# A change to a kernel

A Trainium2 kernel in raw Bass. Each change is traced through the code before it is run; then its result is given, and at the end why.

## The inputs

From the reference program:

~~~python
kernel_name = 'mk_decoder_postln_d1_seqx_r4_506d6e'
~~~

The reference program's inputs, by name, type and shape:

~~~text
x: float32 [32, 128, 256]
ctx_1024: float32 [32, 128, 256]
L0_attn_W_xproj: float32 [96, 256]
L0_attn_W_dt: float32 [256, 64]
L0_attn_b_dt: float32 [256]
L0_attn_A_log: float32 [256, 16]
L0_xattn_Wq: float32 [256, 256]
L0_xattn_Wk: float32 [256, 256]
L0_xattn_Wv: float32 [256, 256]
L0_xattn_Wo: float32 [256, 256]
L0_xattn_ln_gamma: float32 [256]
L0_xattn_ln_beta: float32 [256]
L0_ffn_Wg: float32 [256, 8]
L0_ffn_W1: float32 [8, 256, 1024]
L0_ffn_b1: float32 [8, 1024]
L0_ffn_W2: float32 [8, 1024, 256]
L0_ffn_b2: float32 [8, 256]
~~~

## The kernel

This version passes the check below. Parts that the changes do not touch are left out, as marked.

~~~python
from contextlib import ExitStack
import numpy as np
import concourse.bass as bass
from concourse import mybir
F32 = mybir.dt.float32
BF16 = mybir.dt.bfloat16
F32R = mybir.dt.float32r
I32 = mybir.dt.int32
ALU = mybir.AluOpType
ACT = mybir.ActivationFunctionType
AX = mybir.AxisListType
ds = bass.ds
P = 128
BATCH, SEQ, D = 32, 128, 256
T = BATCH * SEQ
KH = D // P
NT = T // P
NS, R = 16, 64
HEADS, DK = 16, 16
EXPERTS, FF = 8, 1024
TOPK = min(max(int(T * 2 / EXPERTS), 1), T)
EPS = 1e-5
ROW = D + EXPERTS
GB = 4
GT = GB * SEQ
# ... lines 26 to 31 stand in the diff
    dve.tensor_tensor(part[:, 0, :], even, odd, ALU.add)
    dve.tensor_tensor(part[:, 1, :], even, odd, ALU.subtract)
    dve.tensor_tensor(part[:, 2, :], stats[:, :, 2], stats[:, :, 5], ALU.add).then_inc(done, 1)
    dve.wait_ge(done, 3 * before + 1)
    dve.tensor_scalar(mean[:], part[:, 0, :], 0.5, None, ALU.mult)
    dve.scalar_tensor_tensor(part[:, 3, :], part[:, 1, :], 0.25, part[:, 1, :], ALU.mult, ALU.mult).then_inc(done, 1)
    dve.wait_ge(done, 3 * before + 2)
    dve.scalar_tensor_tensor(var[:], part[:, 2, :], 1.0 / D, part[:, 3, :], ALU.mult, ALU.add).then_inc(done, 1)
class Scope:
# ... lines 41 to 43 left out
    def sb(self, name, shape, dt=F32):
        return self.ctx.enter_context(self.nc.sbuf_tensor(f"{self.tag}_{name}", shape, dt))
    def ps(self, name, shape, dt=F32):
        return self.ctx.enter_context(self.nc.psum_tensor(f"{self.tag}_{name}_ps", shape, dt))
# ... lines 48 to 68 stand in the diff
        z_log = s.sb("z_log", [P, KH, GT])
# ... lines 70 to 77 stand in the diff
        stats = s.sb("stats", [P, GB, 6])
        moment = s.sb("moment", [P, GB, 2])
        scaled = s.sb("scaled", [P, GB])
        shift = s.sb("shift", [P, GB])
        zero = s.sb("zero", [P, GB])
# ... lines 83 to 90 stand in the diff
        proj_loaded = s.sem("proj_loaded")
        const_loaded = s.sem("const_loaded")
        x_loaded = [s.sem(f"x_loaded{i}") for i in range(2)]
        zeroed = s.sem("zeroed")
# ... lines 95 to 103 stand in the diff
        z_log_ready = s.sem("z_log_ready")
# ... lines 105 to 115 stand in the diff
        y_started = s.sem("y_started")
        y_copied = s.sem("y_copied")
# ... lines 118 to 121 left out
        scaled_ready = s.sem("scaled_ready")
        shift_ready = s.sem("shift_ready")
# ... lines 124 to 130 stand in the diff
                sp.dma_start(w_proj[:], w_proj_dram).then_inc(proj_loaded, 16)
                sp.dma_start(w_bc[:], w_bc_dram).then_inc(proj_loaded, 16)
                sp.dma_start(xT[0][:], xT_dram[:, :, 0:GT]).then_inc(x_loaded[0], 16)
# ... lines 134 to 149 stand in the diff
                    g = 2 * i + par
                    pe.wait_ge(x_loaded[par], 16 * (i + 1))
# ... lines 152 to 181 stand in the diff
                        last = pe.matmul(y_ps[k][:], ident[0][:], hc[:, n % RING, k, :], start=False, stop=(n == NS - 1))
                    last.then_inc(hc_summed, 1)
                def start_y(i, par):
# ... lines 185 to 188 left out
                    last.then_inc(y_started, 1)
                def turn(g):
# ... lines 191 to 193 left out
                    for j in range(GB):
                        for k in range(KH):
                            c = (j % 2) * D + k * P
                            last = pe.transpose(m_ps[j // 2][:, c:c + P], yT[:, k, j * P:(j + 1) * P], ident[0][:])
                    last.then_inc(turned, 1)
# ... lines 199 to 226 stand in the diff
                with pe.Fori(0, GROUPS // 2 - 1) as i:
                    group(i, 0)
# ... lines 229 to 236 stand in the diff
                    for k in range(KH):
                        c = (j % 2) * D + k * P
                        last = pe.transpose(m_ps[j // 2][:, c:c + P], yT[:, k, j * P:(j + 1) * P], ident[0][:])
                last.then_inc(turned, 1)
# ... lines 241 to 254 stand in the diff
                        act.wait_ge(z_log_ready, g)
                        act.wait_ge(delta_ready, g)
                    for k in range(KH):
                        act.activation(z_abs[:, k, :], m_ps[k][:], ACT.Abs, bias=b_dt[:, k:k + 1]).then_inc(z_abs_ready, 1)
                        act.activation(z_pos[:, k, :], m_ps[k][:], ACT.Relu, bias=b_dt[:, k:k + 1]).then_inc(z_pos_ready, 1)
# ... lines 260 to 262 left out
                def softplus_log(g, first=False):
                    act.wait_ge(z_exp_ready, g + 1)
# ... lines 265 to 277 stand in the diff
                def inv_std(g):
                    act.wait_ge(mv_ready, g + 1)
# ... lines 280 to 283 left out
                def normalise(g):
                    act.wait_ge(shift_ready, g + 1)
                    for j in range(GB):
                        last = act.activation(x1[:, ds(GB * g + j, 1), :].rearrange("p o d -> p (o d)"),
# ... lines 288 to 298 stand in the diff
                        q = STEPS * g + n
                        if n + 2 < STEPS:
                            decays(par, q + 2, n + 2)
                        elif not final:
# ... lines 303 to 334 stand in the diff
                softplus_exp(0)
                softplus_log(0, first=True)
                act.wait_ge(a_ready, 2)
                act.wait_ge(zeroed, 3)
# ... lines 339 to 344 stand in the diff
                group(GROUPS // 2 - 1, 0)
                group(GROUPS // 2 - 1, 1, final=True)
                copy_y(GROUPS)
                inv_std(GROUPS)
# ... lines 349 to 377 stand in the diff
                                               drive_ps[k][:], 0.0, ALU.mult, ALU.add).then_inc(scanned, 1)
                def statistics(g):
                    dve.wait_ge(turned, g + 2)
                    for j in range(GB):
                        last = dve.bn_stats(stats[:, j, :], m_ps[j // 2][:, (j % 2) * D:(j % 2 + 1) * D])
                    last.then_inc(stats_ready, 1)
                    dve.wait_ge(stats_ready, g + 1)
                    dve.wait_ge(shift_ready, g)
                    dve.sem_inc(stats_seen, 1)
# ... lines 387 to 417 stand in the diff
            @block.gpsimd
            def _(pool):
                def step_sizes(i, par, first=False):
                    g = 2 * i + par
                    pool.wait_ge(z_log_ready, g + 1)
                    pool.wait_ge(z_pos_ready, 2 * (g + 1))
# ... lines 424 to 441 stand in the diff
                                       c_sb[:, n % RING, :].unsqueeze(1).broadcast_to([P, KH, GT]), ALU.mult).then_inc(hc_ready, 1)
# ... lines 443 to 464 stand in the diff
                group(GROUPS // 2 - 1, 0)
                group(GROUPS // 2 - 1, 1, final=True)
                shifts(GROUPS)
# ... lines 468 to 472 left out
        last = pe.matmul(out, a_lo, b_hi, start=False, stop=stop and n == len(pairs) - 1, skip_group_check=True)
# ... lines 474 to 485 left out
def attention_phase(nc, x1, ident, gate_all, const, ctxT_dram, table_dram, acc_dram, choice, row, row_stored, finished):
    with ExitStack() as ctx:
        s = Scope(nc, ctx, "attn")
        (q_w_hi, q_w_lo), (kv_w_hi, kv_w_lo), (o_w_hi, o_w_lo) = const.w_parts
        w_g, norm, affine, pick, eps, ident_bf = const.w_g, const.norm, const.affine, const.pick, const.eps, const.ident_bf
# ... lines 491 to 493 left out
        ctxT = [s.sb(f"ctxT{i}", [P, KH, P]) for i in range(2)]
# ... lines 495 to 554 left out
        with nc.Block() as block:
            @block.sync
            def _(sp):
                def load_ctx(q):
                    since(sp, m["ctx_ready"], q.b - 1)
                    sp.dma_start(ctxT[q.parity][:], ctxT_dram[:, :, ds(q.b * SEQ, SEQ)]).then_inc(ctx_loaded[q.parity], 16)
                def store(q):
                    sp.wait_ge(m["gate_ready"], q.b + 1)
                    sp.dma_start(table_dram[ds(q.b * SEQ, SEQ), :], row[q.parity][:]).then_inc(row_stored[q.parity], 16)
                    sp.dma_start(acc_dram[ds(q.b * SEQ, SEQ), :], row[q.parity][:, 0:D]).then_inc(row_stored[q.parity], 16)
# ... lines 565 to 573 left out
            def _(pool):
                def copy_x1(q):
                    since(pool, m["x1_turned"], q.b - 1)
                    pool.tensor_copy(x1b[q.parity][:], x1[:, ds(GB + q.b, 1), :].rearrange("p o d -> p (o d)")).then_inc(m["x1b_ready"], 1)
                def split_ctx(q):
                    pool.wait_ge(ctx_loaded[q.parity], 16 * (q.half + 1))
                    since(pool, m["kv_ready"], q.b - 1)
                    pool.sem_inc(m["ctx_seen"], 1)
                    pool.tensor_copy(ctx_hi[q.parity][:], ctxT[q.parity][:]).then_inc(m["ctx_high"], 1)
                    pool.wait_ge(m["ctx_high"], q.b + 1)
                    pool.tensor_tensor(ctx_lo[q.parity][:], ctxT[q.parity][:], ctx_hi[q.parity][:].bitcast(F32), ALU.subtract).then_inc(m["ctx_ready"], 1)
                def halve_q(q):
                    pool.wait_ge(m["qk_ready"], q.b + 1)
                    since(pool, m["s_ready"], 4 * q.b)
                    pool.sem_inc(m["qb_seen"], 1)
# ... lines 589 to 591 left out
                def round_k(q):
                    since(pool, m["st_ready"], 4 * (q.b - 1))
                    pool.sem_inc(m["k_seen"], 1)
# ... lines 595 to 597 left out
                def rest_of_q(q):
                    pool.wait_ge(m["q_high"], q.b + 1)
                    pool.tensor_tensor(q_lo[q.parity][:], qT[q.parity][:], q_hi[q.parity][:].bitcast(F32), ALU.subtract).then_inc(m["qk_low"], 1)
                def rest_of_k(q):
                    pool.wait_ge(m["k_high"], q.b + 1)
                    pool.tensor_tensor(k_lo[q.parity][:], kT[q.parity][:], k_hi[q.parity][:].bitcast(F32), ALU.subtract).then_inc(m["qk_low"], 1)
                def normalise(q):
                    pool.wait_ge(m["o_rstd_ready"], q.b + 1)
                    since(pool, row_stored[q.parity], 32 * q.half)
                    pool.sem_inc(m["o_rstd_seen"], 1)
                    pool.tensor_scalar(row[q.parity][:, 0:D], res[:], o_mv[:, 0:1], o_rstd[:, 0:1], ALU.subtract,
                                       ALU.mult).then_inc(m["x2_ready"], 1)
                def round_mix(q):
                    pool.wait_ge(m["mix_ready"], q.b + 1)
                    since(pool, m["o_ready"], q.b)
                    pool.sem_inc(m["mix_seen"], 1)
                    pool.tensor_copy(mixT_hi[:], mixT[:]).then_inc(m["mixT_high"], 1)
                def rest_of_mix(q):
                    pool.wait_ge(m["mixT_high"], q.b + 1)
                    pool.tensor_tensor(mixT_lo[:], mixT[:], mixT_hi[:].bitcast(F32), ALU.subtract).then_inc(m["mixT_ready"], 1)
# ... lines 618 to 646 left out
            def _(pe):
# ... lines 648 to 674 left out
                def scores(q):
                    pe.wait_ge(m["qkb_ready"], 2 * (q.b + 1))
                    since(pe, m["exp_done"], 4 * q.b)
                    for k in range(KH):
                        for e in range(2):
                            c = (2 * k + e) * P
                            for j in range(4):
                                rows = slice(32 * j, 32 * j + 32)
# ... lines 683 to 690 left out
                def shifted_scores(q, k):
# ... lines 692 to 694 left out
                    for n, (kx, qx) in enumerate(((k_hi, q_hi), (k_hi, q_lo), (k_lo, q_hi))):
                        for j in range(4):
                            rows = slice(32 * j, 32 * j + 32)
# ... lines 698 to 700 left out
                def subtract_top(q):
                    pe.wait_ge(m["top_ready"], q.b + 1)
                    for k in range(KH):
                        for e in range(2):
                            c = (2 * k + e) * P
                            for j in range(4):
                                rows = slice(32 * j, 32 * j + 32)
# ... lines 708 to 934 left out
        self.w_g = s.sb("w_g", [P, KH, EXPERTS])
        self.norm = s.sb("norm", [P, 2, KH])
        self.even_odd = s.sb("even_odd", [P, 2])
        self.affine = s.sb("affine", [P, 2, 2, KH])
        self.pick = s.sb("pick", [P, HEADS, P], BF16)
# ... lines 940 to 967 left out
        self.before = s.sb("before", [P, P])
# ... lines 969 to 975 left out
class Weights:
    PIECES = 8
# ... lines 978 to 990 left out
    def piece(self, number, parity):
        first = number < self.PIECES
# ... lines 993 to 1033 left out
        bits_i, bits_f, same, before, place = const.bits_i, const.bits_f, const.same, const.before, const.place
# ... lines 1035 to 1249 left out
        self.part = self.number % 2
# ... lines 1251 to 1254 left out
def expert_phase(nc, ident, weights, inputs, lists_dram, table_dram, acc_dram, w1_dram, b1_dram, w2_dram, b2_dram):
    FT = FF // P
    ST = TOPK // P
    HS = ST // 2
    W = HS * P
    PIECES = weights.PIECES
    LAG = 2
    RING_H = 4
    with ExitStack() as ctx:
# ... lines 1264 to 1275 left out
        rows = [s.sb(f"rows{i}", [P, HS, D]) for i in range(2)]
# ... lines 1277 to 1293 left out
        rows_ready = s.sem("rows_ready")
        waited = inputs.waited
        PAIRS = EXPERTS // 2
        def halves(eng, half):
            half(Half(0, 0), before=False)
            for n in range(1, 4):
                half(Half(0, n))
            with eng.Fori(1, PAIRS - 1) as i:
                for n in range(4):
                    half(Half(i, n))
            for n in range(3):
                half(Half(PAIRS - 1, n))
            half(Half(PAIRS - 1, 3), after=False)
        def has_next_expert(h):
            return not (isinstance(h.pair, int) and h.pair == PAIRS - 1 and h.parity == 1)
        with nc.Block() as block:
            @block.sync
            def _(sp):
                def load(pair, par, first=False):
# ... lines 1313 to 1321 left out
                    if not first:
                        sp.wait_ge(rows_ready, ST * (e - 1))
                    sp.dma_start(b2[par][:], b2_dram[ds(e, 1)].broadcast_to([P, D])).then_inc(b2_loaded[par], 16)
# ... lines 1325 to 1332 left out
            def _(pool):
# ... lines 1334 to 1343 left out
                def scatter(h):
                    for t in range(HS):
                        pool.wait_ge(rows_ready, HS * h.u + t + 1)
# ... lines 1347 to 1349 left out
                        pool.sem_inc(waited, 1)
# ... lines 1351 to 1371 left out
            def _(pe):
# ... lines 1373 to 1378 left out
                def first(h, f):
# ... lines 1380 to 1418 left out
            def _(act):
# ... lines 1420 to 1426 left out
                def round_hidden(h, f):
                    act.wait_ge(gelu_done, FT * h.u + f + 1)
                    since(act, hid_used, FT * h.u + f + 1 - RING_H)
                    act.activation(hid_hi[:, f % RING_H, :], hid[:, f % 2, :], ACT.Copy).then_inc(hid_high, 1)
# ... lines 1431 to 1439 left out
            def _(dve):
                def rest_of_hidden(h, f):
                    dve.wait_ge(hid_high, FT * h.u + f + 1)
                    dve.tensor_tensor(hid_lo[:, f % RING_H, :], hid[:, f % 2, :], hid_hi[:, f % RING_H, :].bitcast(F32),
                                      ALU.subtract).then_inc(hid_ready, 1)
                def take_gates(h):
                    for part in range(2):
                        dve.wait_ge(gathered[h.parity][part], 16 * HS * (h.pair + 1))
                    dve.tensor_copy(gate[h.parity][:], xg[h.parity][:, :, ds(D + h.expert, 1)].rearrange("p s o -> p (s o)")).then_inc(gate_ready, 1)
                def split_rows(h, k):
# ... lines 1450 to 1452 left out
                    dve.tensor_tensor(x_lo[h.part][:, k, :], t_ps[k][:], x_hi[h.part][:, k, :].bitcast(F32), ALU.subtract).then_inc(x_ready, 1)
                def weigh(h):
# ... lines 1455 to 1457 left out
                    for b in range(2):
                        dve.tensor_tensor(rows[h.part][:, 2 * b:2 * b + 2, :], o_ps[2 * h.part + b][:].rearrange("p (t d) -> p t d", d=D),
                                          b2[h.parity][:].unsqueeze(1).broadcast_to([P, 2, D]), ALU.add).then_inc(biased, 1)
                    dve.wait_ge(gate_ready, h.expert + 1)
                    for t in range(HS):
# ... lines 1463 to 1465 left out
                        dve.tensor_scalar(rows[h.part][:, t, :], rows[h.part][:, t, :], gate[h.parity][:, n:n + 1], None,
                                          ALU.mult).then_inc(rows_ready, 1)
# ... lines 1468 to 1486 left out
def final_phase(nc, acc_dram, out_dram):
# ... lines 1488 to 1490 left out
    with ExitStack() as ctx:
# ... lines 1492 to 1510 left out
        def rows(dram, c):
            return dram[c * P * C:(c + 1) * P * C, :].rearrange("(p t) d -> p t d", t=C)
        with nc.Block() as block:
            @block.sync
            def _(sp):
                for c in range(CHUNKS):
                    sp.dma_start(a[:, c, :, :], rows(acc_dram, c)).then_inc(loaded[c], 16)
                for c in range(CHUNKS):
                    sp.wait_ge(normed_act, c + 1)
                    sp.wait_ge(normed_pool, c + 1)
                    sp.dma_start(rows(out_dram, c), o[:, c, :, :]).then_inc(stored, 16)
                sp.wait_ge(stored, 16 * CHUNKS)
            @block.vector
            def _(dve):
# ... lines 1525 to 1534 left out
                def shifts(c):
                    dve.wait_ge(rstd_ready, c + 1)
                    dve.scalar_tensor_tensor(shift[:, c, :], moment[:, c, :, 0], -1.0, rstd[:, c, :], ALU.mult, ALU.mult).then_inc(shift_ready, 1)
# ... lines 1538 to 1562 left out
            def _(pool):
                for c in range(CHUNKS):
                    pool.wait_ge(shift_ready, c + 1)
# ... lines 1566 to 1575 stand in the diff
        ident = s.sb("ident", [P, P])
        gate_all = s.sb("gate_all", [P, 2, EXPERTS, NT // 2])
        row = [s.sb(f"row{i}", [P, ROW]) for i in range(2)]
        row_stored = [s.sem(f"row_stored{i}") for i in range(2)]
        choice = ChoiceConstants(s, bits_i, bits_f, same, before, iota, place)
# ... lines 1581 to 1587 stand in the diff
            inputs = ExpertInput(Scope(nc, back, "input"))
            choose_phase(nc, ident, gate_all, row_stored, lists, table, choice, weights, inputs, w1, w2)
            expert_phase(nc, ident, weights, inputs, lists, table, acc, w1, b1, w2, b2)
        final_phase(nc, acc, out)
def kernel(x, ctx_1024, L0_attn_W_xproj, L0_attn_W_dt, L0_attn_b_dt, L0_attn_A_log, L0_xattn_Wq, L0_xattn_Wk,
           L0_xattn_Wv, L0_xattn_Wo, L0_xattn_ln_gamma, L0_xattn_ln_beta, L0_ffn_Wg, L0_ffn_W1, L0_ffn_b1,
           L0_ffn_W2, L0_ffn_b2):
    import ml_dtypes
    import concourse.bacc as bacc
    from concourse.bass_utils import run_bass_kernel_spmd
    def halves(a):
# ... lines 1599 to 1609 stand in the diff
    place = np.zeros((P, 1 + NT), np.float32)
    place[:, 0] = np.arange(P)
    for parity in range(2):
        place[:, 1 + parity * 16:1 + (parity + 1) * 16] = 2 * np.arange(16) + parity
    head_of = np.arange(P) // DK % 2
    even_odd = np.stack([head_of == 0, head_of == 1], axis=1).astype(np.float32)
    pick = np.zeros((P, HEADS, P), ml_dtypes.bfloat16)
    for h in range(HEADS):
        strip, k, e = h % 8 // 2, h // 8, h % 2
        pick[32 * strip + 2 * k + e, h, :] = -1
# ... lines 1620 to 1630 stand in the diff
        "w_kv": halves(np.concatenate([np.asarray(L0_xattn_Wk).T, np.asarray(L0_xattn_Wv).T], axis=1)),
        "w_o": halves(np.asarray(L0_xattn_Wo).T),
        "w_g": halves(np.asarray(L0_ffn_Wg)),
        "norm": np.ascontiguousarray(np.stack([np.asarray(a).reshape(KH, P) for a in (L0_xattn_ln_gamma, L0_xattn_ln_beta)]).transpose(2, 0, 1)),
        "even_odd": even_odd,
        "pick": pick,
        "bits_i": np.tile(bits, (P, 1, 1)),
        "bits_f": np.tile(bits[:-1, 0].astype(np.float32), (P, 1)),
        "same": same.astype(np.float32),
        "before": (same & (np.arange(P)[:, None] < np.arange(P)[None, :])).astype(np.float32),
        "iota": np.tile(np.arange(32, dtype=np.float32), (P, 1)),
# ... lines 1642 to 1653 left out
~~~

## The check

Each version is built for the chip and then run in the instruction-level simulator with its race detector on. The run must end, and the outputs must be finite and agree with the reference within bounds. A version can fail by a data race, a semaphore race, a deadlock, NaN or inf, wrong values, a read of memory that it has not written, or a refusal by the build. The simulator fills memory that was never written with NaN and refuses most reads of bytes that still belong to an earlier tile. The race detector takes semaphore waits and drains, with what follows from them, as order. Queue order serves between TensorE's matmuls and transposes, except in the row-tile case below; on another engine it does not order a compute instruction's write after an earlier compute instruction's read, whatever the distance. It also counts as data races, when nothing orders them, two engines on one PSUM bank and 32-partition quadrant, reads included; two matmuls from different row tiles of one tiling mode into one bank and quadrant; and two Pool instructions in which different Q7 cores both read or both write the same 16 partitions, the cores being counted from each operand's start partition. A wait on an engine's compute instruction covers its earlier compute instructions. Most reads of SBUF or PSUM bytes last written under another tensor's name are refused, padding included.

## Change 1, to the kernel above

~~~diff
--- before.py
+++ after.py
@@ -26,6 +26,8 @@
 GROUPS = T // GT
 RING = 4
 STEPS = NS
+LAG = 3
+POOL_STEPS = (2, 6, 9, 14)
 def merge_moments(dve, stats, stats_ready, stats_count, part, mean, var, done, before):
     even, odd = stats[:, :, 1], stats[:, :, 4]
     dve.wait_ge(stats_ready, stats_count)
@@ -48,21 +50,18 @@
     def sem(self, name):
         self.sems.append(self.ctx.enter_context(self.nc.semaphore(f"{self.tag}_{name}")))
         return self.sems[-1]
-def scan_phase(nc, x1, ident, xT_dram, w_proj_dram, w_bc_dram, w_dt_dram, b_dt_dram, a_log_dram, sel_dram, attention):
+def scan_phase(nc, x1, ident, xT_dram, w_proj_dram, w_bc_dram, w_dt_dram, b_dt_dram, a_log_dram, bc_dram, attention):
     with ExitStack() as ctx:
         s = Scope(nc, ctx, "scan")
         w_proj = s.sb("w_proj", [P, KH, R])
-        w_bc = s.sb("w_bc", [P, KH, 96])
+        w_bc = s.sb("w_bc", [P, KH, 2 * NS])
         w_dt = s.sb("w_dt", [R, D])
         b_dt = s.sb("b_dt", [P, KH])
         a_log = s.sb("a_log", [P, KH, NS])
         a_exp = s.sb("a_exp", [P, KH, NS])
         a_neg = s.sb("a_neg", [P, KH, NS])
-        sel = s.sb("sel", [96, 2 * NS, P], BF16)
         xT = [s.sb(f"xT{i}", [P, KH, GT]) for i in range(2)]
-        bcs = [s.sb(f"bcs{i}", [96, GT], BF16) for i in range(2)]
-        bc_rest = s.sb("bc_rest", [96, GT])
-        bc_mid = s.sb("bc_mid", [96, GT], BF16)
+        rows = s.sb("rows", [2 * NS, GT])
         dt_low = s.sb("dt_low", [R, GT])
         z_abs = s.sb("z_abs", [P, KH, GT])
         z_exp = s.sb("z_exp", [P, KH, GT])
@@ -70,8 +69,10 @@
         z_pos = s.sb("z_pos", [P, KH, GT])
         delta = [s.sb(f"delta{i}", [P, KH, GB, SEQ]) for i in range(2)]
         dx = [s.sb(f"dx{i}", [P, KH, GT]) for i in range(2)]
+        drive = s.sb("drive", [P, KH, GT])
         decay = s.sb("decay", [P, RING, KH, GB, SEQ])
         state = s.sb("state", [P, RING, KH, GT])
+        b_sb = s.sb("b_sb", [P, RING, GT])
         c_sb = s.sb("c_sb", [P, RING, GT])
         hc = s.sb("hc", [P, RING, KH, GT])
         yT = s.sb("yT", [P, KH, GT])
@@ -83,8 +84,7 @@
         ln_var = s.sb("ln_var", [P, GB])
         rstd = s.sb("rstd", [P, GB])
         eps = s.sb("eps", [P, 1])
-        b_ps = s.ps("b", [P, 512])
-        c_ps = s.ps("c", [P, 512])
+        dx_ps = [s.ps(f"dx{i}", [P, 512]) for i in range(KH)]
         drive_ps = [s.ps(f"drive{i}", [P, 512]) for i in range(KH)]
         y_ps = [s.ps(f"y{i}", [P, 512]) for i in range(KH)]
         m_ps = [s.ps(f"m{i}", [P, 512]) for i in range(2)]
@@ -95,9 +95,10 @@
         a_ready = s.sem("a_ready")
         proj_ready = s.sem("proj_ready")
         dt_copied = s.sem("dt_copied")
-        bc_high = s.sem("bc_high")
-        bc_step = s.sem("bc_step")
-        bcs_ready = s.sem("bcs_ready")
+        rows_ready = s.sem("rows_ready")
+        rows_stored = s.sem("rows_stored")
+        b_loaded = [s.sem(f"b_loaded{i}") for i in range(RING)]
+        c_loaded = [s.sem(f"c_loaded{i}") for i in range(RING)]
         z_ready = s.sem("z_ready")
         z_abs_ready = s.sem("z_abs_ready")
         z_exp_ready = s.sem("z_exp_ready")
@@ -105,11 +106,11 @@
         z_pos_ready = s.sem("z_pos_ready")
         delta_ready = s.sem("delta_ready")
         dx_ready = s.sem("dx_ready")
+        dx_copied = s.sem("dx_copied")
         decay_ready = s.sem("decay_ready")
-        b_ready = s.sem("b_ready")
-        c_ready = s.sem("c_ready")
-        c_copied = s.sem("c_copied")
         drive_ready = s.sem("drive_ready")
+        drive_made = s.sem("drive_made")
+        drive_copied = s.sem("drive_copied")
         scanned = s.sem("scanned")
         hc_ready = s.sem("hc_ready")
         hc_summed = s.sem("hc_summed")
@@ -124,7 +125,13 @@
         lv_ready = s.sem("lv_ready")
         rstd_ready = s.sem("rstd_ready")
         normed = s.sem("normed")
-        consts = 5
+        consts = 4
+        def pool_drives(g, n):
+            return len(POOL_STEPS) * g + len([x for x in POOL_STEPS if x <= n])
+        def dve_drives(g, n):
+            return KH * ((STEPS - len(POOL_STEPS)) * g + len([x for x in range(n + 1) if x not in POOL_STEPS]))
+        def slot_use(g, n):
+            return 16 * (STEPS // RING * g + n // RING + 1)
         with nc.Block() as block:
             @block.sync
             def _(sp):
@@ -134,16 +141,60 @@
                 sp.dma_start(w_dt[:], w_dt_dram).then_inc(const_loaded, 16)
                 sp.dma_start(b_dt[:], b_dt_dram).then_inc(const_loaded, 16)
                 sp.dma_start(a_log[:], a_log_dram).then_inc(const_loaded, 16)
-                sp.dma_start(sel[:], sel_dram).then_inc(const_loaded, 16)
                 sp.dma_start(ident[0][:], ident[1]).then_inc(const_loaded, 16)
+                def store_rows(i, par):
+                    g = 2 * i + par
+                    sp.wait_ge(rows_ready, g + 1)
+                    sp.dma_start(bc_dram[par], rows[:]).then_inc(rows_stored, 16)
+                def load_b(i, par, n, first=False):
+                    g = 2 * i + par
+                    if n == 0:
+                        sp.wait_ge(rows_stored, 16 * (g + 1))
+                    if not first:
+                        back, m = (g, n - RING) if n >= RING else (g - 1, n - RING + STEPS)
+                        if m in POOL_STEPS:
+                            sp.wait_ge(drive_made, pool_drives(back, m))
+                        else:
+                            sp.wait_ge(drive_ready, dve_drives(back, m))
+                    sp.dma_start(b_sb[:, n % RING, :], bc_dram[par, n:n + 1, :].broadcast_to([P, GT])).then_inc(b_loaded[n % RING], 16)
+                def load_c(i, par, n):
+                    g = 2 * i + par
+                    if n == 0:
+                        sp.wait_ge(rows_stored, 16 * (g + 1))
+                    sp.wait_ge(hc_ready, STEPS * g + n + 1)
+                    sp.dma_start(c_sb[:, n % RING, :], bc_dram[par, NS + n:NS + n + 1, :].broadcast_to([P, GT])
+                                 ).then_inc(c_loaded[n % RING], 16)
+                def group(i, par, fetch, final=False):
+                    g = 2 * i + par
+                    for n in range(STEPS):
+                        if n == STEPS - RING - 1 and not final:
+                            store_rows(i + par, 1 - par)
+                        ahead = n + RING
+                        if ahead < STEPS:
+                            load_b(i, par, ahead)
+                        elif not final:
+                            load_b(i + par, 1 - par, ahead - STEPS)
+                        ahead = n + RING - 1
+                        if ahead < STEPS:
+                            load_c(i, par, ahead)
+                        elif not final:
+                            load_c(i + par, 1 - par, ahead - STEPS)
+                        if n == STEPS - 2 and fetch:
+                            sp.wait_ge(y_started, g + 1)
+                            sp.wait_ge(dx_ready, g + 1)
+                            sp.dma_start(xT[par][:], xT_dram[:, :, ds((g + 2) * GT, GT)]).then_inc(x_loaded[par], 16)
+                store_rows(0, 0)
+                for n in range(RING):
+                    load_b(0, 0, n, first=True)
                 sp.dma_start(xT[1][:], xT_dram[:, :, GT:2 * GT]).then_inc(x_loaded[1], 16)
+                for n in range(RING - 1):
+                    load_c(0, 0, n)
                 attention.load(sp)
-                with sp.Fori(1, GROUPS // 2) as i:
-                    for par in range(2):
-                        g = 2 * i + par
-                        sp.wait_ge(y_started, g - 1)
-                        sp.wait_ge(dx_ready, g - 1)
-                        sp.dma_start(xT[par][:], xT_dram[:, :, ds(g * GT, GT)]).then_inc(x_loaded[par], 16)
+                with sp.Fori(0, GROUPS // 2 - 1) as i:
+                    group(i, 0, True)
+                    group(i, 1, True)
+                group(GROUPS // 2 - 1, 0, False)
+                group(GROUPS // 2 - 1, 1, False, final=True)
             @block.tensor
             def _(pe):
                 def project(i, par, first=False):
@@ -152,30 +203,16 @@
                     if not first:
                         pe.wait_ge(normed, g + 1)
                     for k in range(KH):
-                        pe.matmul(m_ps[0][0:R, :], w_proj[:, k, :], xT[par][:, k, :], start=(k == 0), stop=(k == KH - 1))
-                    for k in range(KH):
-                        last = pe.matmul(m_ps[1][0:96, :], w_bc[:, k, :], xT[par][:, k, :], start=(k == 0), stop=(k == KH - 1))
+                        pe.matmul(m_ps[1][0:2 * NS, :], w_bc[:, k, :], xT[par][:, k, :], start=(k == 0), stop=(k == KH - 1))
+                    for k in range(KH):
+                        last = pe.matmul(m_ps[0][0:R, :], w_proj[:, k, :], xT[par][:, k, :], start=(k == 0), stop=(k == KH - 1))
                     last.then_inc(proj_ready, 1)
-                def step_size(i, par):
-                    g = 2 * i + par
+                def step_size(g):
                     pe.wait_ge(dt_copied, g + 1)
-                    pe.wait_ge(bc_high, g + 1)
-                    pe.wait_ge(bc_step, 4 * g + 1)
+                    pe.wait_ge(rows_ready, g + 1)
                     for k in range(KH):
                         last = pe.matmul(m_ps[k][:], w_dt[:, k * P:(k + 1) * P], dt_low[:], start=True, stop=True)
                     last.then_inc(z_ready, 1)
-                def broadcast_b(i, par, n):
-                    g = 2 * i + par
-                    q = STEPS * g + n
-                    if n == 0:
-                        pe.wait_ge(bcs_ready, g + 1)
-                    pe.wait_ge(drive_ready, KH * q + 1)
-                    pe.matmul(b_ps[:], sel[:, n, :], bcs[par][:], start=True, stop=True).then_inc(b_ready, 1)
-                def broadcast_c(i, par, n):
-                    q = STEPS * (2 * i + par) + n
-                    pe.wait_ge(c_copied, q + 1)
-                    mm = pe.matmul(c_ps[:], sel[:, NS + n, :], bcs[par][:], start=True, stop=True)
-                    mm.then_inc(c_ready, 1)
                 def add_state(q, n):
                     pe.wait_ge(hc_ready, q + 1 + RING)
                     for k in range(KH):
@@ -199,28 +236,20 @@
                 def group(i, par, final=False):
                     g = 2 * i + par
                     for n in range(STEPS):
-                        ahead = (i, par, n + 1) if n + 1 < STEPS else None if final else (i + par, 1 - par, 0)
-                        if ahead:
-                            broadcast_b(*ahead)
-                        if n == 2:
+                        if n == LAG:
                             start_y(i, par)
-                        add_state(STEPS * g + n - 2, (n - 2) % STEPS)
-                        if ahead:
-                            broadcast_c(*ahead)
-                        if n == 3:
+                        add_state(STEPS * g + n - LAG, (n - LAG) % STEPS)
+                        if n == LAG + 1:
                             turn(g)
                         if not final:
                             if n == 7:
                                 project(i + par, 1 - par)
                             if n == 9:
-                                step_size(i + par, 1 - par)
-                pe.sem_inc(c_ready, 1)
+                                step_size(g + 1)
                 pe.wait_ge(proj_loaded, 16 * 2)
                 project(0, 0, first=True)
                 pe.wait_ge(const_loaded, 16 * consts)
-                step_size(0, 0)
-                broadcast_b(0, 0, 0)
-                broadcast_c(0, 0, 0)
+                step_size(0)
                 pe.wait_ge(zeroed, 3)
                 for k in range(KH):
                     pe.matmul(y_ps[k][:], ident[0][:], hc[:, RING - 1, k, :], start=True, stop=False)
@@ -229,8 +258,8 @@
                     group(i, 1)
                 group(GROUPS // 2 - 1, 0)
                 group(GROUPS // 2 - 1, 1, final=True)
-                add_state(STEPS * GROUPS - 2, NS - 2)
-                add_state(STEPS * GROUPS - 1, NS - 1)
+                for n in range(NS - LAG, NS):
+                    add_state(STEPS * (GROUPS - 1) + n, n)
                 turn_last = GROUPS
                 pe.wait_ge(y_copied, turn_last + 1)
                 for j in range(GB):
@@ -241,14 +270,13 @@
             @block.scalar
             def _(act):
                 nc.scalar.preload_act_table_set("natural_log_exp_and_others")
+                def copy_rows(g, first=False):
+                    act.wait_ge(proj_ready, g + 1)
+                    if not first:
+                        act.wait_ge(rows_stored, 16 * g)
+                    act.activation(rows[:], m_ps[1][0:2 * NS, :], ACT.Copy).then_inc(rows_ready, 1)
                 def copy_low(g):
-                    act.wait_ge(proj_ready, g + 1)
                     act.activation(dt_low[:], m_ps[0][0:R, :], ACT.Copy).then_inc(dt_copied, 1)
-                def high_part(i, par, first=False):
-                    g = 2 * i + par
-                    if not first:
-                        act.wait_ge(c_ready, STEPS * (g - 1) + 1)
-                    act.activation(bcs[par][:], m_ps[1][0:96, :], ACT.Copy).then_inc(bc_high, 1)
                 def softplus_parts(g, first=False):
                     act.wait_ge(z_ready, g + 1)
                     if not first:
@@ -265,13 +293,26 @@
                     if not first:
                         act.wait_ge(delta_ready, g)
                     act.activation(z_log[:], z_exp[:], ACT.Ln, bias=1.0).then_inc(z_log_ready, 1)
+                def copy_dx(i, par, first=False):
+                    g = 2 * i + par
+                    act.wait_ge(dx_ready, g + 1)
+                    if not first:
+                        act.wait_ge(drive_ready, dve_drives(g - 1, STEPS - 1))
+                    for k in range(KH):
+                        act.activation(dx_ps[k][:], dx[par][:, k, :], ACT.Copy).then_inc(dx_copied, 1)
                 def decays(par, q, n):
                     act.wait_ge(scanned, KH * (q + 1))
                     for k in range(KH):
                         act.activation(decay[:, n % RING, k, :, 1:SEQ], delta[par][:, k, :, 1:SEQ], ACT.Exp,
                                        scale=a_neg[:, k, n:n + 1]).then_inc(decay_ready, 1)
+                def copy_drive(g, n):
+                    q = STEPS * g + n
+                    act.wait_ge(drive_made, pool_drives(g, n))
+                    for k in range(KH):
+                        act.wait_ge(scanned, KH * (q + RING - 1) + k + 1)
+                        act.activation(drive_ps[k][:], drive[:, k, :], ACT.Copy).then_inc(drive_copied, 1)
                 def copy_y(g):
-                    act.wait_ge(hc_summed, STEPS * g + 4)
+                    act.wait_ge(hc_summed, STEPS * g + 2 + LAG)
                     act.wait_ge(turned, g)
                     act.activation(yT[:, 0, :], y_ps[0][:], ACT.Copy)
                     act.activation(yT[:, 1, :], y_ps[1][:], ACT.Copy).then_inc(y_copied, 1)
@@ -288,11 +329,6 @@
                                               m_ps[j // 2][:, (j % 2) * D:(j % 2 + 1) * D], ACT.Identity,
                                               bias=shift[:, j:j + 1], scale=rstd[:, j:j + 1])
                     last.then_inc(normed, 1)
-                def middle_part(i, par):
-                    g = 2 * i + par
-                    act.wait_ge(bc_step, 4 * g + 1)
-                    act.activation(bcs[par][32:64, :], bc_rest[32:64, :], ACT.Copy).then_inc(bc_step, 1)
-                    act.activation(bc_mid[64:96, :], bc_rest[64:96, :], ACT.Copy).then_inc(bc_step, 1)
                 def group(i, par, final=False):
                     g = 2 * i + par
                     for n in range(STEPS):
@@ -303,32 +339,29 @@
                             if n + 2 == STEPS:
                                 act.wait_ge(delta_ready, g + 2)
                             decays(1 - par, q + 2, n + 2 - STEPS)
-                        act.wait_ge(c_ready, q + 2)
-                        act.wait_ge(hc_ready, q + 1)
-                        act.activation(c_sb[:, n % RING, :], c_ps[:], ACT.Copy).then_inc(c_copied, 1)
-                        if n == 2:
+                        if n + 1 in POOL_STEPS:
+                            copy_drive(g, n + 1)
+                        if n == LAG:
                             copy_y(g)
-                        if n == 5:
+                        if n == LAG + 3:
                             inv_std(g)
-                        if n == 7:
+                        if n == LAG + 4:
                             normalise(g)
                         if not final:
                             if n == 8:
+                                copy_rows(g + 1)
                                 copy_low(g + 1)
-                                high_part(i + par, 1 - par)
-                            if n == 9:
-                                middle_part(i + par, 1 - par)
                             if n == 10:
                                 softplus_parts(g + 1)
                                 softplus_exp(g + 1)
                             if n == 11:
                                 softplus_log(g + 1)
-                act.sem_inc(c_copied, 1)
+                            if n == 15:
+                                copy_dx(i + par, 1 - par)
                 act.sem_inc(turned, 1)
                 act.sem_inc(normed, 1)
+                copy_rows(0, first=True)
                 copy_low(0)
-                high_part(0, 0, first=True)
-                middle_part(0, 0)
                 act.wait_ge(const_loaded, 16 * consts)
                 act.activation(a_exp[:], a_log[:], ACT.Exp).then_inc(a_ready, 1)
                 softplus_parts(0, first=True)
@@ -339,6 +372,7 @@
                 act.wait_ge(delta_ready, 1)
                 for n in range(2):
                     decays(0, n, n)
+                copy_dx(0, 0, first=True)
                 with act.Fori(0, GROUPS // 2 - 1) as i:
                     group(i, 0)
                     group(i, 1)
@@ -349,29 +383,22 @@
                 normalise(GROUPS)
             @block.vector
             def _(dve):
-                def split(i, par):
-                    g = 2 * i + par
-                    dve.wait_ge(bc_high, g + 1)
-                    dve.tensor_tensor(bc_rest[:], m_ps[1][0:96, :], bcs[par][:], ALU.subtract).then_inc(bc_step, 1)
-                def last_part(i, par):
-                    g = 2 * i + par
-                    dve.wait_ge(bc_step, 4 * g + 3)
-                    dve.tensor_tensor(bcs[par][64:96, :], bc_rest[64:96, :], bc_mid[64:96, :], ALU.subtract).then_inc(bc_step, 1)
-                    dve.wait_ge(bc_step, 4 * g + 4)
-                    dve.sem_inc(bcs_ready, 1)
-                def drives(i, par, n):
-                    g = 2 * i + par
+                def drives(g, n):
                     q = STEPS * g + n
-                    if n == 0:
-                        dve.wait_ge(dx_ready, g + 1)
-                    dve.wait_ge(b_ready, q + 1)
-                    for k in range(KH):
+                    dve.wait_ge(b_loaded[n % RING], slot_use(g, n))
+                    for k in range(KH):
+                        if n == 0:
+                            dve.wait_ge(dx_copied, KH * g + k + 1)
                         dve.wait_ge(scanned, KH * (q + RING - 1) + k + 1)
-                        dve.tensor_tensor(drive_ps[k][:], dx[par][:, k, :], b_ps[:], ALU.mult).then_inc(drive_ready, 1)
-                def scan(q, n):
+                        dve.tensor_tensor(drive_ps[k][:], dx_ps[k][:], b_sb[:, n % RING, :], ALU.mult).then_inc(drive_ready, 1)
+                def scan(g, n):
+                    q = STEPS * g + n
                     dve.wait_ge(hc_ready, q + 1)
                     for k in range(KH):
-                        dve.wait_ge(drive_ready, KH * q + k + 2)
+                        if n in POOL_STEPS:
+                            dve.wait_ge(drive_copied, KH * pool_drives(g, n) + k + 1)
+                        else:
+                            dve.wait_ge(drive_ready, dve_drives(g, n) - KH + k + 1)
                         dve.wait_ge(decay_ready, KH * (q + 1) + k + 1)
                         dve.tensor_tensor_scan(state[:, n % RING, k, :],
                                                decay[:, n % RING, k, :, :].rearrange("p b t -> p (b t)"),
@@ -387,31 +414,23 @@
                     for j in range(GB):
                         last = dve.bn_aggr(moment[:, j, :], stats[:, j, :])
                     last.then_inc(mv_ready, 1)
-                def group(i, par, final=False):
-                    g = 2 * i + par
+                def group(g, final=False):
                     for n in range(STEPS):
-                        q = STEPS * g + n
-                        drives(i, par, n)
-                        scan(q, n)
-                        if n == 4:
+                        if n not in POOL_STEPS:
+                            drives(g, n)
+                        scan(g, n)
+                        if n == LAG + 2:
                             statistics(g)
-                        if n == 8 and not final:
-                            split(i + par, 1 - par)
-                        if n == 10 and not final:
-                            last_part(i + par, 1 - par)
-                dve.sem_inc(drive_ready, 1)
                 dve.sem_inc(scanned, KH * RING)
                 dve.memset(decay[:].rearrange("p r k b t -> p (r k b) t")[:, :, 0], 0.0).then_inc(zeroed, 1)
                 dve.memset(eps[:], EPS).then_inc(zeroed, 1)
-                split(0, 0)
                 dve.wait_ge(a_ready, 1)
                 dve.tensor_scalar(a_neg[:], a_exp[:], -1.0, None, ALU.mult).then_inc(a_ready, 1)
-                last_part(0, 0)
                 with dve.Fori(0, GROUPS // 2 - 1) as i:
-                    group(i, 0)
-                    group(i, 1)
-                group(GROUPS // 2 - 1, 0)
-                group(GROUPS // 2 - 1, 1, final=True)
+                    group(2 * i)
+                    group(2 * i + 1)
+                group(GROUPS - 2)
+                group(GROUPS - 1, final=True)
                 dve.wait_ge(const_loaded, 16 * consts)
                 attention.prepare(dve, ident[0])
                 statistics(GROUPS)
@@ -424,18 +443,28 @@
                     if not first:
                         pool.wait_ge(decay_ready, KH * STEPS * (g - 1) + KH)
                     pool.tensor_tensor(delta[par][:].rearrange("p k b t -> p k (b t)"), z_log[:], z_pos[:], ALU.add).then_inc(delta_ready, 1)
-                def step_inputs(i, par):
+                def step_inputs(i, par, first=False):
                     g = 2 * i + par
                     pool.wait_ge(delta_ready, g + 1)
+                    if not first:
+                        pool.wait_ge(dx_copied, KH * g)
                     pool.tensor_tensor(dx[par][:], delta[par][:].rearrange("p k b t -> p k (b t)"), xT[par][:], ALU.mult).then_inc(dx_ready, 1)
+                def make_drive(g, par, n):
+                    if n == POOL_STEPS[0]:
+                        pool.wait_ge(dx_ready, g + 1)
+                    pool.wait_ge(b_loaded[n % RING], slot_use(g, n))
+                    pool.wait_ge(drive_copied, KH * pool_drives(g, n))
+                    pool.tensor_tensor(drive[:], dx[par][:], b_sb[:, n % RING, :].unsqueeze(1).broadcast_to([P, KH, GT]),
+                                       ALU.mult).then_inc(drive_made, 1)
                 def shifts(g):
                     pool.wait_ge(rstd_ready, g + 1)
                     pool.tensor_tensor(scaled[:], moment[:, :, 0], rstd[:], ALU.mult).then_inc(scaled_ready, 1)
                     pool.wait_ge(scaled_ready, g + 1)
                     pool.wait_ge(normed, g + 1)
                     pool.tensor_tensor(shift[:], zero[:], scaled[:], ALU.subtract).then_inc(shift_ready, 1)
-                def outputs(q, n):
-                    pool.wait_ge(c_copied, q + 2)
+                def outputs(g, n):
+                    q = STEPS * g + n
+                    pool.wait_ge(c_loaded[n % RING], slot_use(g, n))
                     pool.wait_ge(scanned, KH * (q + 1 + RING))
                     pool.wait_ge(hc_summed, q + 1)
                     pool.tensor_tensor(hc[:, n % RING, :, :], state[:, n % RING, :, :],
@@ -443,22 +472,30 @@
                 def group(i, par, final=False):
                     g = 2 * i + par
                     for n in range(STEPS):
-                        outputs(STEPS * g + n, n)
-                        if n == 5:
+                        if n + 3 in POOL_STEPS:
+                            make_drive(g, par, n + 3)
+                        elif n + 3 - STEPS in POOL_STEPS and not final:
+                            make_drive(g + 1, 1 - par, n + 3 - STEPS)
+                        outputs(g, n)
+                        if n == LAG + 3:
                             shifts(g)
                         if not final:
                             if n == 11:
                                 step_sizes(i + par, 1 - par)
                             if n == 12:
                                 step_inputs(i + par, 1 - par)
-                pool.sem_inc(hc_summed, RING - 2)
+                pool.sem_inc(hc_summed, RING - LAG)
                 pool.sem_inc(decay_ready, 2)
+                pool.sem_inc(drive_copied, KH)
                 pool.memset(zero[:], 0.0)
-                pool.memset(hc[:, RING - 2:RING, :, :], 0.0).then_inc(zeroed, 1)
+                pool.memset(hc[:, RING - LAG:RING, :, :], 0.0).then_inc(zeroed, 1)
                 pool.wait_ge(zeroed, 3)
                 pool.sem_inc(hc_ready, RING)
                 step_sizes(0, 0, first=True)
-                step_inputs(0, 0)
+                step_inputs(0, 0, first=True)
+                for n in POOL_STEPS:
+                    if n < 3:
+                        make_drive(0, 0, n)
                 with pool.Fori(0, GROUPS // 2 - 1) as i:
                     group(i, 0)
                     group(i, 1)
@@ -1566,10 +1603,11 @@
                     for t in range(C - BY_POOL, C):
                         last = pool.tensor_scalar(o[:, c, t, :], a[:, c, t, :], rstd[:, c, t:t + 1], shift[:, c, t:t + 1], ALU.mult, ALU.add)
                     last.then_inc(normed_pool, 1)
-def build(nc, xT, w_proj, w_bc, w_dt, b_dt, a_log, sel, ident_dram, ctxT, w_q, w_kv, w_o, w_g, norm, even_odd, pick,
+def build(nc, xT, w_proj, w_bc, w_dt, b_dt, a_log, ident_dram, ctxT, w_q, w_kv, w_o, w_g, norm, even_odd, pick,
           bits_i, bits_f, same, before, iota, place, w1, b1, w2, b2, out):
     table = nc.dram_tensor("table", (T, ROW), F32, kind="Internal").ap()
     acc = nc.dram_tensor("acc", (T, D), F32, kind="Internal").ap()
+    rows = nc.dram_tensor("rows", (2, 2 * NS, GT), F32, kind="Internal").ap()
     lists = nc.dram_tensor("lists", (EXPERTS, TOPK), I32, kind="Internal").ap()
     with ExitStack() as ctx:
         s = Scope(nc, ctx, "all")
@@ -1581,7 +1619,7 @@
         with ExitStack() as front:
             x1 = Scope(nc, front, "front").sb("x1", [P, GB + NT, D])
             attention = AttentionConstants(Scope(nc, front, "xattn"), w_q, w_kv, w_o, w_g, norm, even_odd, pick)
-            scanned = scan_phase(nc, x1, (ident, ident_dram), xT, w_proj, w_bc, w_dt, b_dt, a_log, sel, attention)
+            scanned = scan_phase(nc, x1, (ident, ident_dram), xT, w_proj, w_bc, w_dt, b_dt, a_log, rows, attention)
             attention_phase(nc, x1, ident, gate_all, attention, ctxT, table, acc, choice, row, row_stored, scanned)
         with ExitStack() as back:
             weights = Weights(Scope(nc, back, "weights"))
@@ -1599,11 +1637,6 @@
         return np.ascontiguousarray(a.reshape(KH, P, -1).transpose(1, 0, 2))
     x = np.asarray(x)
     w_xproj = np.asarray(L0_attn_W_xproj)
-    w_bc = np.concatenate([w_xproj[R:]] * 3, axis=0)
-    sel = np.zeros((96, 2 * NS, P), ml_dtypes.bfloat16)
-    for part in range(3):
-        for n in range(2 * NS):
-            sel[32 * part + n, n, :] = 1
     bits = np.array([[n << shift for n in (1, 2, 3)] for shift in range(28, -1, -2)] + [[0, 0, 0]], np.int32)
     expert_of = np.arange(P) // (P // EXPERTS)
     same = expert_of[:, None] == expert_of[None, :]
@@ -1620,11 +1653,10 @@
     arrays = {
         "xT": halves(x.reshape(T, D).T),
         "w_proj": halves(w_xproj[:R].T),
-        "w_bc": halves(w_bc.T),
+        "w_bc": halves(w_xproj[R:].T),
         "w_dt": np.ascontiguousarray(np.asarray(L0_attn_W_dt).T),
         "b_dt": np.ascontiguousarray(np.asarray(L0_attn_b_dt).reshape(KH, P).T),
         "a_log": halves(np.asarray(L0_attn_A_log)),
-        "sel": sel,
         "ident": np.eye(P, dtype=np.float32),
         "ctxT": halves(np.asarray(ctx_1024).reshape(T, D).T),
         "w_q": halves(np.asarray(L0_xattn_Wq).T),
~~~

### Trace

1. The hunks, in order.
- Constants `LAG = 3` and `POOL_STEPS = (2, 6, 9, 14)` arrive.
- Scan buffers: `sel`, `bcs`, `bc_rest` and `bc_mid` go; `rows`, `drive` and `b_sb` come; `w_bc` narrows to 32 columns.
- PSUM: `b_ps` and `c_ps` give way to `dx_ps[0..1]`.
- Semaphores: the `bc_*`, `b_ready`, `c_ready` and `c_copied` set goes; `rows_ready`, `rows_stored`, `b_loaded[4]`, `c_loaded[4]`, `dx_copied`, `drive_made` and `drive_copied` come.
- Sync: stores `rows` to DRAM, reloads B and C rows broadcast, and fetches `xT`.
- Tensor: broadcasts go; `add_state` lags by 3; `start_y` moves to n=3 and `turn` to n=4.
- Scalar: `copy_rows`, `copy_dx` and `copy_drive` come, and the `copy_y` wait changes.
- Vector: drives read `dx_ps` and `b_sb`; pool steps are skipped.
- Pool: `make_drive` comes, seeds change, and three `hc` slots are zeroed.
- Build: `rows` DRAM tensor added; `sel` dropped.

2. Space. Removed per partition: 8192 + 2048 + 2048 + 1024 + 512 = 13824 bytes. Added: 2048 + 4096 + 8192 = 14336. Growth is 512 bytes, and the whole total cannot be formed from the printed lines. PSUM: dx 2, drive 2, y 2, m 2 makes 8 banks, the 8 the Trainium skill's PSUM page gives. Pool's new operands (`drive`, `dx`, `b_sb`) are all SBUF, so the ban on PSUM for that engine is respected.

3. DRAM rows. Is `bc_dram[par]` overwritten while still being read? `store_rows` for g+1 comes at n=11 of group g. By n=10, `load_c(g,13)` has waited `hc_ready` for output (g,9), and `load_b(g,14)` has waited for drive (g,10). Those consumers waited on every B and C load of group g-1, so those loads had landed. `rows_stored` is waited at 16*(g+1) before the next store is issued, so each store is waited separately. That suspicion closes.

4. Slots of `b_sb`. `slot_use(0,0)` = 16, `slot_use(0,4)` = 32, `slot_use(1,0)` = 80. The load for step 4 waits `dve_drives(0,0)` = 2. The load for step 6 waits `drive_made` ≥ `pool_drives(0,2)` = 1. Across groups, step 2 of g+1 waits for (g,14), which is 4g+4. Each earlier load was consumed before its slot is refilled. `c_sb` step n waits `hc_ready` ≥ 16g+n+1, which with the seed of 4 means output n-4 is done.

5. Drives. For step 2 of group 0, Pool makes `drive` with `drive_copied` ≥ 2 (the seed is KH = 2). Scalar waits `drive_made` ≥ 1 and `scanned` ≥ 2*(2+3)+k+1 = 11+k, which is scan 1 with the seed of 8. Vector waits `drive_copied` ≥ 2+k+1. For step 6, Pool waits for 4, both copies of step 2. Vector's `drive_ps[k]` write at step 3 waits for `scanned` of step 2. These PSUM accesses are ordered by semaphore.

6. `dx`. Can `step_inputs` for g+1 overwrite `dx` that Pool itself still reads for g-1? The last such read is `make_drive(g-1,14)`. `make_drive(g,2)` waited for its `drive_copied`, so the read is finished. Scalar's copy of g-1 is covered by `dx_copied` ≥ KH*(g+1). `copy_dx(g+1)` waits `dve_drives(g,15)` before overwriting `dx_ps`.

7. Lag bookkeeping: the seed. Old: `pool.sem_inc(hc_summed, RING - 2)` gave 2, and group 0 had two warm-up additions. New: `pool.sem_inc(hc_summed, RING - LAG)` gives 1, and three warm-up additions. The additions at n=0, 1, 2 carry q = -3, -2, -1 and slots 13%4 = 1, 14%4 = 2, 15%4 = 3, which `hc[:, RING - LAG:RING, :, :]` zeroes. They wait `hc_ready` ≥ 2, 3, 4, met by the seed of 4. After addition q, `hc_summed` is q+5. Pool's `outputs` waits q+1, the addition of q-4: correct.

8. Lag bookkeeping: the copy of y. `act.wait_ge(hc_summed, STEPS * g + 2 + LAG)` waits for 16g+5. The last addition belonging to the previous group is q = 16g-1, which gives 16g+4. The old wait was `STEPS * g + 4`, and the old addition count gave the same q+5, so 4 was exact. Is the new value one too many? The count 16g+5 is produced by the addition q = 16g, at n=3, which Tensor issues after `start_y(i, par)`.

9. First group. `hc_summed` runs 1 at the seed, then 2, 3, 4 after Tensor's n=0, 1, 2. Scalar at n=3 sits on `hc_summed` ≥ 5. Tensor at n=3 first runs `start_y`, whose body is partly left out. If it waits for `y_copied`, as an overwrite of `y_ps` after Scalar's read would need, Scalar waits on Tensor and Tensor on Scalar. That hidden line alone does not carry the verdict; the final count is visible.

10. Final count. Every increment in the printed code: seed 1; one per `add_state` (`last.then_inc(hc_summed, 1)`). The groups make 8*16 = 128 calls, and the tail `for n in range(NS - LAG, NS)` makes 3. The total is 1 + 128 + 3 = 132. The closing `copy_y(GROUPS)` waits 16*8 + 2 + 3 = 133. The old code had 2 + 128 + 2 = 132 against a wait of 132. So Scalar can never pass its last `copy_y`; the final `pe.wait_ge(y_copied, turn_last + 1)` also needs that copy.

11. Remaining places. The fetch at n=14 waits `y_started` g+1 and `dx_ready` g+1, the same counts as before after shifting by two groups. `project` for g+1 still waits on `normed` from `normalise(g)` at n=7. `make_drive` for step 2 of the next group at n=15 follows `step_inputs` at n=12. No other fault is seen in these.

12. Weighing. The `hc_summed` threshold is one too high after the seed fell with the lag. It stalls certainly at the last copy, and, given a `y_copied` wait in `start_y`, already in group 0. If that wait were missing, y would be overwritten unordered, but the old kernel passed with the same reuse of `y_ps`, so an ordering wait there is the likely reading. The forecast is a run that stops with Scalar and Tensor waiting on each other.

Verdict before the run: it deadlocks (chance of passing: 2 in 100).

### Result

The version deadlocked.

~~~text
DeadlockException: Deadlock detected!
simulate(): machine quiescent with 18 timeline(s) still parked — deadlock:
  Core 0: PE waits for ACT, ACT waits for PE.
  The program has branches, so an instruction said to be still to come may never run.
  Core 0: PE is stuck at I-613 (Matmult, kernel.py:225): scan_y_copied (Sem140) is 0 and must be >= 1. ACT I-1065 (Activation, kernel.py:318) would add 1, but comes 2 instructions after I-1063, where ACT is stuck; 4 more instructions would add to it.
  Core 0: ACT is stuck at I-1063 (EventSemaphore, just before kernel.py:317): scan_hc_summed (Sem138) is 4 and must be >= 5. PE I-599 (Matmult, kernel.py:219)
~~~

## Trying a fix

Steps 8 to 10 found it. ACT I-1063 waits for `scan_hc_summed` ≥ 5 while it holds 4, and PE I-613 waits for `scan_y_copied` ≥ 1. `copy_y` asks `2 + LAG`; seed `RING - LAG` plus `LAG` additions gives exactly `RING`, which the repair must ask.

~~~diff
--- before.py
+++ after.py
@@ -313,5 +313,5 @@
                         act.activation(drive_ps[k][:], drive[:, k, :], ACT.Copy).then_inc(drive_copied, 1)
                 def copy_y(g):
-                    act.wait_ge(hc_summed, STEPS * g + 2 + LAG)
+                    act.wait_ge(hc_summed, STEPS * g + RING)
                     act.wait_ge(turned, g)
                     act.activation(yT[:, 0, :], y_ps[0][:], ACT.Copy)
~~~

The wait becomes 16g+4, the count after addition q = 16g-1, so `copy_y` reads finished sums and releases `start_y`. The last wait, 132, equals the total of 1 + 128 + 3. No space or other count changes. The remaining risk is a second fault behind the early stop, in the `drive` handoffs or the DRAM row reloads; recounting those waits shows none. Chance of passing: 90 in 100.

The patched version passed the check.

The run confirms that the count of 4 in group 0 is reached, that the later groups run to the end and that the outputs agree; the patched version was not run on a chip. The patch cures the fault: it drops one increment that the copy never needed and keeps order, overlap and the whole change. No other printed place waits on `hc_summed` with `LAG` in its count. The other hunks passed only together, so none is proven alone.

## Why change 1 failed

The rule comes from the code: a threshold may count only increments issued before the step that itself waits on the waiter. For `copy_y(g)` those are the seed and the additions up to q = 16g-1. Before the change the seed was 2 with two warm-up additions, so 4 was exact.

A chip would hang too: both waits are real semaphore waits, and Tensor and Scalar each run their own stream in order, with MATMULs in program order by the Trainium skill's PSUM page. Not run on a chip.

The trace in hindsight. The forecast was right. Steps 8 and 9 decided it, and both hold: the threshold is 16g+5 against the 16g+4 available before `start_y`.

Step 10's total also holds, though the run stops earlier, in group 0.

Step 9 rested on the left-out body of `start_y`, and step 12 called its wait "the likely reading"; the message settles it by showing PE stuck on `scan_y_copied`. Step 2 could not form the space total; the version reached simulation, so it fitted.

To carry over. When a pipeline lag changes, recompute each semaphore threshold from the new seed plus the increments issued before the handshake; a seed of RING - LAG and LAG warm-up additions sum to RING, whatever the lag.
